# A change to a kernel

A Trainium2 kernel in Tile for eight cores. Each change is traced through the code before it is run; then its result is given, and at the end why.

## The inputs

From the reference program:

~~~python
kernel_name = 'mk_seq_postln_d1_jaxref_r2_9bd3cb'
~~~

The reference program's inputs, by name, type and shape, before any split over the cores:

~~~text
L0_attn_x: bfloat16 [4, 2048, 512]
L0_attn_band_importance: bfloat16 [1, 1024]
L0_attn_Wq: bfloat16 [512, 512]
L0_attn_bq: bfloat16 [512]
L0_attn_Wk: bfloat16 [512, 512]
L0_attn_bk: bfloat16 [512]
L0_attn_Wv: bfloat16 [512, 512]
L0_attn_bv: bfloat16 [512]
L0_attn_Wo: bfloat16 [512, 512]
L0_attn_bo: bfloat16 [512]
L0_attn_gamma: bfloat16 [512]
L0_attn_beta: bfloat16 [512]
L0_ffn_weight: bfloat16 [512, 512]
~~~

## The kernel

This version passes the check below.

~~~python
import numpy as np
from contextlib import ExitStack
from concourse import mybir
import concourse.bass as bass
BF = mybir.dt.bfloat16
F16 = mybir.dt.float16
I32 = mybir.dt.int32
F32 = mybir.dt.float32
ACT = mybir.ActivationFunctionType
OP = mybir.AluOpType
AX = mybir.AxisListType
ET = mybir.EngineType
D = 512
L = 2048
LB = 1024
HG = 4
KT = 16
QBS = [(0, 256), (256, 256), (512, 256), (768, 128), (896, 128)]
SCALE = 1.0 / float(np.sqrt(32.0))
EPS = 1e-5
RND = 192.0
RS = 1.0 / float(np.sqrt(512.0))
def input_shard_spec():
    return {"L0_attn_x": (("core_a", "core_b"), None, None)}
def _hadamard():
    h = np.array([[1.0]])
    while h.shape[0] < D:
        h = np.block([[h, h], [h, -h]])
    return h
class Jobs:
    STEP = 1810
    def __init__(self):
        self.items = []
        self.now = 0
        self.budget = 0
        self.done = set()
        self.dve = 0
        self.bank = 0
        self.holder = None
        self.spent = 0
    def add(self, name, gen, lane=None, cost=525, after=0):
        self.items.append([name, gen, after, lane, cost])
    def _step(self, item, used=0):
        item = self.holder or item
        try:
            pe, evac, *more = next(item[1])
        except StopIteration:
            self.done.add(item[0]); print("JOB", item[0], self.now/1000)
            self.items.remove(item)
            return 0
        self.spent += pe
        if evac is None:
            self.holder = item
            item[4] = pe
            return pe
        self.holder = None
        rest, item[4] = more
        self.dve = max(self.dve, self.now + used + pe) + evac
        if pe:
            self.bank = self.dve + 150
        self.dve += rest
        item[2] = self.dve + 150
        return pe
    def new_step(self, budget):
        self.budget = budget
    def pull(self):
        self.now += self.STEP / 2
        used = 0
        while True:
            lanes, pick, at = set(), None, self.now + used
            if self.holder:
                if self.holder[4] <= self.budget:
                    pick = self.holder
            elif self.dve - at <= 1200:
                for it in self.items:
                    if it[3] is not None and it[3] in lanes:
                        continue
                    if it[2] <= at and (not it[4] or self.bank <= at and it[4] <= self.budget):
                        pick = it
                        break
                    lanes.add(it[3])
            if pick is None:
                break
            pe = self._step(pick, used)
            used += pe
            self.budget -= pe
    def need(self, name):
        while name not in self.done:
            self._step(next(it for it in self.items if it[0] == name))
    def flush(self):
        while self.items:
            self._step(self.items[0])
def kernel(tc, ins, outs):
    nc = tc.nc
    x = ins["L0_attn_x"]
    out = outs[0][:, :, :].flatten_outer_dims().rearrange("(r i p) d -> i p r d", r=8, p=128)
    ident_d = nc.inline_tensor(np.eye(128).astype(mybir.dt.np(BF)), name="ident_c")
    had_d = nc.inline_tensor(_hadamard().astype(mybir.dt.np(F16)), name="hada_c")
    with ExitStack() as st:
        E = st.enter_context
        cst = E(tc.sbuf_pool(name="cst", bufs=1))
        pp = E(tc.sbuf_pool(name="pp", bufs=12))
        wk = E(tc.sbuf_pool(name="wk", bufs=1))
        sm = E(tc.sbuf_pool(name="sm", bufs=4))
        gt = E(tc.sbuf_pool(name="gt", bufs=2))
        S_ps = E(tc.psum_pool(name="S_ps", bufs=3))
        A_ps = E(tc.psum_pool(name="A_ps", bufs=1))
        X_ps = E(tc.psum_pool(name="X_ps", bufs=1))
        E(tc.manual_schedule(engines={ET.PE, ET.Activation, ET.DVE, ET.Pool, ET.SP}))
        V, A, G, T = nc.vector, nc.scalar, nc.gpsimd, nc.tensor
        ident = cst.tile([128, 128], BF, name="ident")
        xr = cst.tile([128, 8, D], BF, name="xr")
        wf = cst.tile([128, 4, D], BF, name="wf")
        mwork = gt.tile([128, 8, D], BF, name="every")
        bcol = cst.tile([128, 3, 4], BF, name="bcol")
        wT = {n: cst.tile([128, 4, D], BF, name="wT_" + n) for n in "kqvof"}
        xT = cst.tile([128, 4, L], BF, name="xT")
        wkey = {"k": "L0_attn_Wk", "q": "L0_attn_Wq", "v": "L0_attn_Wv", "o": "L0_attn_Wo"}
        half = nc.sync.partition_id() % 2
        start = [half * 1024, 1024 - half * 1024]
        def load_wT(n, a, b):
            nc.sync.dma_start_transpose(out=wT[n][:, :, a:b], in_=ins[wkey[n]][a:b, :])
        def load_xT(a, b):
            o, r = a // 1024, a % 1024
            nc.sync.dma_start_transpose(out=xT[:, :, a:b], in_=x[0, bass.ds(start[o] + r, b - a), :])
        nc.scalar.dma_start(out=ident[:], in_=ident_d[:, :])
        wkq = gt.tile([128, 8, D], BF, name="every")
        for i, n in enumerate("kqv"):
            nc.scalar.dma_start(out=wkq[:, i, :], in_=ins[wkey[n]][0:128, :])
        work = mwork[0:1, 0:3, :].rearrange("p a d -> p (a d)")
        nc.gpsimd.dma_start(out=work[:, 0:LB], in_=ins["L0_attn_band_importance"][:, :])
        for i, nm in enumerate(("L0_attn_bk", "L0_attn_bq", "L0_attn_bv")):
            nc.gpsimd.dma_start(out=bcol[:, i, :], in_=ins[nm][:].rearrange("(c p) -> p c", p=128))
        ident16 = cst.tile([128, 128], F16, name="ident16")
        load_xT(0, 256)
        load_xT(256, 512)
        load_xT(512, 1024)
        load_xT(1024, 1536)
        load_xT(1536, 2048)
        for n in "kqv":
            load_wT(n, 128, 512)
        load_wT("o", 0, 512)
        nc.sync.dma_start(out=wf[:], in_=ins["L0_ffn_weight"][:, :].rearrange("(c p) d -> p c d", p=128))
        nc.sync.dma_start(out=xr[:], in_=x[0, bass.ds(start[0], 1024), :].rearrange("(t p) d -> p t d", p=128))
        hada_t = cst.tile([128, 4, D], F16, name="hada_t")
        nc.sync.dma_start(out=hada_t[:], in_=had_d[:, :].rearrange("(c p) d -> p c d", p=128))
        bc = cst.tile([128, 3, D], BF, name="bc")
        gamma, beta, bo_b = bc[:, 0, :], bc[:, 1, :], bc[:, 2, :]
        for i, nm in enumerate(("L0_attn_gamma", "L0_attn_beta", "L0_attn_bo")):
            nc.sync.dma_start(out=bc[:, i, :], in_=ins[nm][:].rearrange("(a d) -> a d", a=1).broadcast_to([128, D]))
        kT = cst.tile([128, HG, L], BF, name="kT")
        qT = cst.tile([128, HG, 1024], BF, name="qT")
        v = cst.tile([128, KT, 16, 33], BF, name="v")
        mcol = cst.tile([128, KT], F32, name="mcol")
        one = cst.tile([1, 1], BF, name="one")
        G.memset(one[:], 1.0)
        G.tensor_copy(ident16[:], ident[:])
        bqk = cst.tile([128, 2, 4], F32, name="bqk")
        wide = [False]
        def side(dt):
            if wide[0]:
                t = S_ps.tile([128, 1024], F32, name="S")
                f = t[:, 0:512]
            else:
                t = X_ps.tile([128, 512], F32, name="side")
                f = t[:, :]
            return f if dt == F32 else f.bitcast(dt)
        def f_tr(oc):
            def g():
                ps = side(BF)
                for c in range(4):
                    T.transpose(ps[:, c * 128:(c + 1) * 128], wf[:, oc, c * 128:(c + 1) * 128], ident[:])
                V.tensor_copy(wT["f"][:, :, oc * 128:(oc + 1) * 128], ps[:, 0:512].rearrange("p (c k) -> p c k", c=4))
                yield 280, 330, 0, 0
            return g()
        def proj_job(n, hg, a, b, act=False):
            dst, bi = (kT, 0) if n == "k" else (qT, 1)
            def g():
                ps = side(F32)[:, 0:b - a]
                for c in range(4):
                    T.matmul(ps, lhsT=wT[n][:, c, hg * 128:(hg + 1) * 128], rhs=xT[:, c, a:b], start=c == 0, stop=c == 3)
                    if c == 1 and b - a == 512:
                        yield 525, None
                if act:
                    A.activation(dst[:, hg, a:b], ps, ACT.Identity, bias=bqk[:, bi, hg:hg + 1])
                else:
                    V.tensor_scalar(dst[:, hg, a:b], ps, bqk[:, bi, hg:hg + 1], None, op0=OP.add)
                yield b - a, 600, 0, 0
            return g()
        def v_job(hg, k4):
            def g():
                ps = side(F32)
                for i in range(4):
                    kt = k4 * 4 + i
                    for c in range(4):
                        T.matmul(ps[:, i * 128:(i + 1) * 128], lhsT=xT[:, c, kt * 128:(kt + 1) * 128], rhs=wT["v"][:, c, hg * 128:(hg + 1) * 128], start=c == 0, stop=c == 3)
                    if i == 1:
                        yield 550, None
                V.tensor_tensor(v[:, k4 * 4:(k4 + 1) * 4, hg * 4:(hg + 1) * 4, 0:32], ps.rearrange("p (i h d) -> p i h d", i=4, h=4),
                                mcol[:, k4 * 4:(k4 + 1) * 4].unsqueeze(2).unsqueeze(3).broadcast_to([128, 4, 4, 32]), op=OP.mult)
                yield 550, 600, 0, 0
            return g()
        keep = mwork[0:1, 5:7, :].rearrange("p a d -> p (a d)")
        def mask_top():
            top = cst.tile([1, 8], BF, name="top8")
            G.memset(work[:, LB:LB + 8], 3.0e38)
            V.max(out=top[:], in_=work[:, 0:LB])
            V.memset(top[:, 3:8], 3.0e38)
            V.match_replace(out=work[:, 0:LB + 8], in_to_replace=top[:], in_values=work[:, 0:LB + 8], imm_value=-3.3e38)
            V.tensor_scalar(keep, work[:, 0:LB], -3.2e38, None, op0=OP.is_gt)
        def mask_job():
            ps = side(F32)
            for kt in range(8):
                T.matmul(ps[:, kt:kt + 1], lhsT=keep[:, kt * 128:(kt + 1) * 128], rhs=one[:], start=True, stop=True)
            mnat = cst.tile([128, 24], F32, name="mnat")
            V.memset(mnat[:], 1.0)
            V.tensor_copy(mnat[:, 0:8], ps[:, 0:8])
            V.tensor_copy(mnat[:, 16:24], ps[:, 0:8])
            hv = V.partition_id() % 2
            V.tensor_copy(mcol[:], mnat[:, bass.ds(hv * 8, 16)])
            G.tensor_copy(v[:, :, :, 32], mcol[:].unsqueeze(2).broadcast_to([128, KT, 16]))
            yield 560, 600, 300, 0
        J = Jobs()
        wide[0] = True
        junk = cst.tile([128, 512], BF, name="junk")
        V.memset(junk[:], 0.0)
        jexp = sm.tile([128, 1], F32, name="jexp")
        A.activation(jexp[:], junk[:, 0:1], ACT.Exp)
        acc = [A_ps.tile([128, 512], F32, name="acc")]
        def warm(n):
            for _ in range(n):
                T.matmul(acc[0][:, 264:512], lhsT=ident[:], rhs=junk[:, 0:248], start=True, stop=True, skip_group_check=True)
        def w_first(i, n):
            ps = side(BF)
            for c in range(4):
                T.transpose(ps[:, c * 128:(c + 1) * 128], wkq[:, i, c * 128:(c + 1) * 128], ident[:])
            A.copy(wT[n][:, :, 0:128], ps[:, 0:512].rearrange("p (c k) -> p c k", c=4))
        for _ in range(5):
            T.matmul(acc[0][:], lhsT=junk[:, 0:128], rhs=junk[:], start=True, stop=True)
        w_first(0, "k")
        w_first(1, "q")
        warm(4)
        G.tensor_copy(bqk[:], bcol[:, 0:2, :])
        mask_top()
        for g in (proj_job("k", 0, 0, 256, True), proj_job("q", 0, 0, 256, True)):
            for _ in g:
                pass
        w_first(2, "v")
        warm(2)
        J.add("k0a", proj_job("k", 0, 256, 512))
        J.done.add("k00")
        J.add("mask", mask_job())
        J.add("v00", v_job(0, 0))
        J.add("k01", proj_job("k", 0, 512, 1024))
        J.add("v01", v_job(0, 1))
        J.add("k02", proj_job("k", 0, 1024, 1536))
        J.add("v02", v_job(0, 2))
        J.add("k03", proj_job("k", 0, 1536, 2048))
        J.add("v03", v_job(0, 3))
        J.add("q0b", proj_job("q", 0, 256, 512))
        J.add("q0c", proj_job("q", 0, 512, 1024))
        for hg in range(1, 4):
            J.add("k%d0" % hg, proj_job("k", hg, 0, 512))
            J.add("q%da" % hg, proj_job("q", hg, 0, 512))
            J.add("v%d0" % hg, v_job(hg, 0))
            for i in range(1, 4):
                J.add("k%d%d" % (hg, i), proj_job("k", hg, i * 512, (i + 1) * 512))
                J.add("v%d%d" % (hg, i), v_job(hg, i))
            J.add("q%dc" % hg, proj_job("q", hg, 512, 1024))
        cb = cst.tile([128, D], F32, name="cb")
        def o_job():
            bvr = wk.tile([128, 4, 128], BF, name="cT0")
            G.tensor_copy(bvr[:], bcol[:, 2, :].unsqueeze(2).broadcast_to([128, 4, 128]))
            ps = side(F32)
            for c in range(4):
                T.matmul(ps, lhsT=bvr[:, c, :], rhs=wT["o"][:, c, :], start=c == 0, stop=c == 3)
            V.tensor_tensor(cb[:], ps, bo_b, op=OP.add)
            yield 1050, 600, 0, 0
        def f_job():
            for oc in range(4):
                wq = wf
                s = sm.tile([128, 4], F32, name="fs")
                V.tensor_reduce(s[:, 0:1], wq[:, oc, :], axis=AX.X, op=OP.add, apply_absolute_value=True)
                V.tensor_scalar(s[:, 1:2], s[:, 0:1], 1.0 / D, 1e-5, op0=OP.mult, op1=OP.max)
                V.tensor_scalar(s[:, 2:3], s[:, 1:2], 0.5, None, op0=OP.mult)
                V.tensor_scalar(s[:, 3:4], s[:, 1:2], -0.5, None, op0=OP.mult)
                a = wk.tile([128, D], BF, name="qq0")
                b = wk.tile([128, D], BF, name="qq1")
                V.tensor_scalar(a[:], wq[:, oc, :], s[:, 2:3], s[:, 1:2], op0=OP.is_gt, op1=OP.mult)
                V.tensor_scalar(b[:], wq[:, oc, :], s[:, 3:4], s[:, 1:2], op0=OP.is_lt, op1=OP.mult)
                V.tensor_tensor(wq[:, oc, :], a[:], b[:], op=OP.subtract)
                yield 0, 0, 2400, 280
                yield from f_tr(oc)
        J.add("o", o_job(), cost=800, after=45000)
        J.add("f", f_job(), cost=0, after=45000)
        ctx = {}
        tail = [False]
        def rstd(mv):
            r = sm.tile([128, 4], F32, name="rstd")
            V.tensor_scalar(r[:, 0:1], mv[:, 1:2], EPS, None, op0=OP.add)
            V.tensor_scalar(r[:, 1:2], mv[:, 1:2], EPS, -0.5, op0=OP.add, op1=OP.mult)
            V.tensor_scalar(r[:, 2:3].bitcast(I32), r[:, 0:1].bitcast(I32), -0.5, float(0x5F3759DF), op0=OP.mult, op1=OP.add)
            for _ in range(2):
                V.scalar_tensor_tensor(r[:, 3:4], r[:, 2:3], r[:, 1:2], r[:, 2:3], op0=OP.mult, op1=OP.mult)
                V.scalar_tensor_tensor(r[:, 2:3], r[:, 3:4], 1.5, r[:, 2:3], op0=OP.add, op1=OP.mult)
            return r[:, 2:3]
        def stats(src, nm):
            s6 = sm.tile([128, 6], F32, name="s6")
            mv = sm.tile([128, 2], F32, name=nm)
            V.bn_stats(out=s6[:], in_=src)
            V.bn_aggr(out=mv[:], in_=s6[:])
            return mv
        def post_job(t, cx, off):
            i = t % 3
            def w(shape, dt, nm):
                return wk.tile(shape, dt, name=nm + str(i))
            xb, xc = w([128, D], F32, "xb"), w([128, D], F32, "xc")
            G.tensor_tensor(xc[:], xr[:, t, :], cb[:], op=OP.add)
            G.tensor_tensor(xb[:], xr[:, t, :], beta, op=OP.add)
            ps = side(BF)
            for c in range(4):
                T.transpose(ps[:, c * 128:(c + 1) * 128], cx[:, off, c * 128:(c + 1) * 128], ident[:])
            cT = w([128, 4, 128], BF, "cT")
            V.tensor_copy(cT[:], ps[:, 0:512].rearrange("p (c k) -> p c k", c=4))
            yield 280, 330, 0, 525
            ps = side(F32)
            for c in range(4):
                T.matmul(ps, lhsT=cT[:, c, :], rhs=wT["o"][:, c, :], start=c == 0, stop=c == 3)
                if c == 1:
                    yield 525, None
            y = w([128, D], F32, "y")
            V.tensor_tensor(y[:], ps, xc[:], op=OP.add)
            mv1 = stats(y[:], "mv1")
            r1 = rstd(mv1)
            yield 525, 600, 2000, 0
            V.scalar_tensor_tensor(y[:], y[:], mv1[:, 0:1], gamma, op0=OP.subtract, op1=OP.mult)
            z = w([128, D], F32, "z")
            V.scalar_tensor_tensor(z[:], y[:], r1, xb[:], op0=OP.mult, op1=OP.add)
            mv2 = stats(z[:], "mv2")
            yield 0, 0, 2100, 0
            r2 = rstd(mv2)
            x1 = w([128, D], F16, "x1")
            V.tensor_scalar(x1[:], z[:], mv2[:, 0:1], r2, op0=OP.subtract, op1=OP.mult)
            yield 0, 0, 1700, 280
            ps = side(F16)
            for c in range(4):
                T.transpose(ps[:, c * 128:(c + 1) * 128], x1[:, c * 128:(c + 1) * 128], ident16[:])
            zT = w([128, 4, 128], F16, "zT")
            V.tensor_copy(zT[:], ps[:, 0:512].rearrange("p (c k) -> p c k", c=4))
            yield 280, 330, 0, 525
            f = sm.tile([128, 4], F32, name="f4")
            ps = side(F32)
            for c in range(4):
                T.matmul(ps, lhsT=zT[:, c, :], rhs=hada_t[:, c, :], start=c == 0, stop=c == 3)
                if c == 1:
                    yield 525, None
            V.tensor_reduce(f[:, 0:1], ps, axis=AX.X, op=OP.max, apply_absolute_value=True)
            V.tensor_scalar(f[:, 1:2], f[:, 0:1], RS, 1e-5, op0=OP.mult, op1=OP.max)
            V.reciprocal(f[:, 2:3], f[:, 1:2])
            V.tensor_scalar(f[:, 2:3], f[:, 2:3], 7.0 * RS, None, op0=OP.mult)
            qq = w([128, D], BF, "qq")
            V.tensor_scalar(qq[:], ps, f[:, 2:3], RND, op0=OP.mult, op1=OP.add)
            V.tensor_scalar(f[:, 3:4], f[:, 1:2], 1.0 / 7.0, None, op0=OP.mult)
            yield 525, 1900, 100, 280
            ps = side(BF)
            for c in range(4):
                T.transpose(ps[:, c * 128:(c + 1) * 128], qq[:, c * 128:(c + 1) * 128], ident[:])
            qTt = w([128, 4, 128], BF, "qTt")
            V.tensor_scalar(qTt[:], ps[:, 0:512].rearrange("p (c k) -> p c k", c=4), RND, 7.0, op0=OP.subtract, op1=OP.min)
            yield 280, 450, 0, 525
            ps = side(F32)
            for c in range(4):
                T.matmul(ps, lhsT=qTt[:, c, :], rhs=wT["f"][:, c, :], start=c == 0, stop=c == 3)
                if c == 1:
                    yield 525, None
            V.scalar_tensor_tensor(y[:], ps, f[:, 3:4], x1[:], op0=OP.mult, op1=OP.add)
            mv3 = stats(y[:], "mv3")
            yield 525, 600, 800, 0
            r3 = rstd(mv3)
            o = w([128, D], BF, "o")
            (V if tail[0] else G).tensor_scalar(o[:], y[:], mv3[:, 0:1], r3, op0=OP.subtract, op1=OP.mult)
            yield 0, 0, 1200, 0
            every = gt.tile([128, 8, D], BF, name="every")
            with tc.collective(replica_groups=[list(range(8))], shared_outs=[every[:]], sems=1) as cc:
                (recv,) = cc.sems
                cc.remote_dma_broadcast_einops(every[:], o[:], remote_sem=recv, repeat="R p f -> S p R f")
                cc.wait_inc(recv, 16, acquire=[every[:]])
            nc.sync.dma_start(out=out[t], in_=every[:])
            yield 0, 0, 0, 0
        order = [(hg, qb) for hg in (0, 1) for qb in (0, 1, 2)] + [(2, 0), (2, 1), (3, 0), (3, 1), (2, 2), (3, 2)] + [(hg, qb) for qb in (3, 4) for hg in range(4)]
        steps = []
        for hg, qb in order:
            nk = 512 // QBS[qb][1]
            for k0 in range(0, KT, nk):
                steps.append((hg, qb, k0, nk))
        P = {}
        def qk(s):
            hg, qb, k0, nk = steps[s]
            q0, qn = QBS[qb]
            if hg == 0 and qb == 0 and k0 < 4:
                if k0 == 2:
                    J.need("k0a")
            else:
                J.need("k%d%d" % (hg, (k0 + nk - 1) // 4))
            if (hg, qb) != (0, 0):
                J.need("q%d%s" % (hg, ("b" if hg == 0 else "a") if q0 + qn <= 512 else "c"))
            Sx = [S_ps.tile([128, 1024], F32, name="S") for _ in range(2)]
            for k in range(nk):
                kt = k0 + k
                for h in range(4):
                    T.matmul(Sx[h // 2][:, (h % 2) * 512 + k * qn:(h % 2) * 512 + (k + 1) * qn], lhsT=kT[32 * h:32 * h + 32, hg, kt * 128:(kt + 1) * 128],
                             rhs=qT[32 * h:32 * h + 32, hg, q0:q0 + qn], start=True, stop=True, tile_position=(32 * h, 0))
            for hh in range(2):
                p = pp.tile([128, 1024], BF, name="p")
                A.activation(p[:], Sx[hh][:], ACT.Exp, scale=SCALE)
                P[s, hh] = p
        def av(s):
            hg, qb, k0, nk = steps[s]
            q0, qn = QBS[qb]
            if k0 == 0 and s:
                acc[0] = A_ps.tile([128, 512], F32, name="acc")
            nq = qn // 128
            a = acc[0][:, 0:nq * 132].rearrange("p (t h d) -> p t h d", t=nq, h=4)
            J.need("v%d%d" % (hg, k0 // 4))
            for k in range(nk):
                kt = k0 + k
                for h in range(4):
                    for t in range(nq):
                        o = (h % 2) * 512 + k * qn + t * 128
                        T.matmul(a[:, t, h, :], lhsT=P[s, h // 2][:, o:o + 128], rhs=v[:, kt, hg * 4 + h, :],
                                 start=kt == 0 and t == 0 and h == 0, stop=kt == KT - 1, skip_group_check=True)
            if k0 + nk < KT and s >= 8:
                lack = 350 - J.spent
                J.spent = 0
                while lack > 0:
                    T.matmul(acc[0][:, 264:512], lhsT=ident[:], rhs=junk[:, 0:248], start=False, stop=True, skip_group_check=True)
                    lack -= 130
            if k0 + nk == KT:
                if hg == 0:
                    ctx[qb] = wk.tile([128, nq, D], BF, name="ctx%d" % qb)
                rc = sm.tile([128, 2, 4], F32, name="rc")
                V.reciprocal(rc[:, 0:nq, :], a[:, :, :, 32])
                V.tensor_tensor(ctx[qb][:, :, hg * 128:(hg + 1) * 128].rearrange("p t (h d) -> p t h d", h=4), a[:, :, :, 0:32],
                                rc[:, 0:nq, :].unsqueeze(3).broadcast_to([128, nq, 4, 32]), op=OP.mult)
                J.dve = max(J.dve, J.now) + 500
                if hg == 3:
                    for t in range(nq):
                        tt = q0 // 128 + t
                        J.add("post%d" % tt, post_job(tt, ctx[qb], t), lane="post%d" % (tt % 3), cost=280)
        N = len(steps)
        nav = 0
        resume = 0
        def lag(s):
            return max(1, 6 - s // 3) if s < 18 else 1
        first = {0: ("k0a", "mask"), 1: ("v00", "k01"), 2: ("v01",), 3: ("k02",), 4: ("v02",), 5: ("k03",), 6: ("v03",)}
        qk(0)
        for n in first.pop(0):
            J.need(n)
        for s in range(N):
            if s == 6:
                wide[0] = False
            if s + 1 < N:
                qk(s + 1)
            for n in first.pop(s + 1, ()):
                J.need(n)
            if s >= 7:
                J.new_step(850)
                J.pull()
            k = 0
            while nav + lag(s) <= s + 1 and k < 2 and s >= resume:
                av(nav)
                if steps[nav][2] + steps[nav][3] == KT:
                    resume = s + 2
                if k:
                    J.budget -= 400
                nav += 1
                k += 1
            if s >= 7:
                J.pull()
        while nav < N:
            av(nav)
            nav += 1
        wide[0] = True
        tail[0] = True
        J.flush()
~~~

## The check

Each version is built for the chip and then run in the instruction-level simulator with its race detector on. The run must end, and the outputs must be finite and agree with the reference within bounds. A version can fail by a data race, a semaphore race, a deadlock, NaN or inf, wrong values, a read of memory that it has not written, or a refusal by the build. The simulator fills memory that was never written with NaN and refuses most reads of bytes that still belong to an earlier tile. Tile gives a tile its slot at its first write; tiles of one tag take their slots in the order in which the code first writes them, while other ready work may be reordered; a deadlock over slots is found when the kernel is built.

## Change 1, to the kernel above

~~~diff
--- before.py
+++ after.py
@@ -32,58 +32,50 @@
     def __init__(self):
         self.items = []
         self.now = 0
-        self.budget = 0
+        self.cur = 0
         self.done = set()
         self.dve = 0
         self.bank = 0
-        self.holder = None
         self.spent = 0
-    def add(self, name, gen, lane=None, cost=525, after=0):
+    def add(self, name, gen, lane=None, cost=1050, after=0):
         self.items.append([name, gen, after, lane, cost])
-    def _step(self, item, used=0):
-        item = self.holder or item
+    def _step(self, item):
         try:
-            pe, evac, *more = next(item[1])
+            pe, evac, rest, item[4] = next(item[1])
         except StopIteration:
             self.done.add(item[0]); print("JOB", item[0], self.now/1000)
             self.items.remove(item)
-            return 0
+            return
         self.spent += pe
-        if evac is None:
-            self.holder = item
-            item[4] = pe
-            return pe
-        self.holder = None
-        rest, item[4] = more
-        self.dve = max(self.dve, self.now + used + pe) + evac
+        self.cur += pe
+        self.dve = max(self.dve, self.cur + 100) + evac
         if pe:
             self.bank = self.dve + 150
         self.dve += rest
         item[2] = self.dve + 150
-        return pe
-    def new_step(self, budget):
-        self.budget = budget
-    def pull(self):
-        self.now += self.STEP / 2
-        used = 0
+    def begin(self, taken):
+        self.now += self.STEP
+        self.cur = self.now + taken
+    def fill(self, limit):
+        end = self.now + limit
         while True:
-            lanes, pick, at = set(), None, self.now + used
-            if self.holder:
-                if self.holder[4] <= self.budget:
-                    pick = self.holder
-            elif self.dve - at <= 1200:
-                for it in self.items:
-                    if it[3] is not None and it[3] in lanes:
-                        continue
-                    if it[2] <= at and (not it[4] or self.bank <= at and it[4] <= self.budget):
-                        pick = it
+            lanes, pick, at = set(), None, end
+            for it in self.items:
+                if it[3] is not None and it[3] in lanes:
+                    continue
+                lanes.add(it[3])
+                if not it[4]:
+                    if it[2] <= end and self.dve - self.cur <= 1000:
+                        pick, at = it, self.cur
                         break
-                    lanes.add(it[3])
+                    continue
+                t = max(self.cur, it[2], self.bank)
+                if t + it[4] <= end and t < at and self.dve - t - it[4] <= 800:
+                    pick, at = it, t
             if pick is None:
                 break
-            pe = self._step(pick, used)
-            used += pe
-            self.budget -= pe
+            self.cur = at
+            self._step(pick)
     def need(self, name):
         while name not in self.done:
             self._step(next(it for it in self.items if it[0] == name))
@@ -179,13 +171,11 @@
                 ps = side(F32)[:, 0:b - a]
                 for c in range(4):
                     T.matmul(ps, lhsT=wT[n][:, c, hg * 128:(hg + 1) * 128], rhs=xT[:, c, a:b], start=c == 0, stop=c == 3)
-                    if c == 1 and b - a == 512:
-                        yield 525, None
                 if act:
                     A.activation(dst[:, hg, a:b], ps, ACT.Identity, bias=bqk[:, bi, hg:hg + 1])
                 else:
                     V.tensor_scalar(dst[:, hg, a:b], ps, bqk[:, bi, hg:hg + 1], None, op0=OP.add)
-                yield b - a, 600, 0, 0
+                yield 2 * (b - a), 600, 0, 0
             return g()
         def v_job(hg, k4):
             def g():
@@ -194,11 +184,9 @@
                     kt = k4 * 4 + i
                     for c in range(4):
                         T.matmul(ps[:, i * 128:(i + 1) * 128], lhsT=xT[:, c, kt * 128:(kt + 1) * 128], rhs=wT["v"][:, c, hg * 128:(hg + 1) * 128], start=c == 0, stop=c == 3)
-                    if i == 1:
-                        yield 550, None
                 V.tensor_tensor(v[:, k4 * 4:(k4 + 1) * 4, hg * 4:(hg + 1) * 4, 0:32], ps.rearrange("p (i h d) -> p i h d", i=4, h=4),
                                 mcol[:, k4 * 4:(k4 + 1) * 4].unsqueeze(2).unsqueeze(3).broadcast_to([128, 4, 4, 32]), op=OP.mult)
-                yield 550, 600, 0, 0
+                yield 1100, 600, 0, 0
             return g()
         keep = mwork[0:1, 5:7, :].rearrange("p a d -> p (a d)")
         def mask_top():
@@ -322,17 +310,15 @@
                 T.transpose(ps[:, c * 128:(c + 1) * 128], cx[:, off, c * 128:(c + 1) * 128], ident[:])
             cT = w([128, 4, 128], BF, "cT")
             V.tensor_copy(cT[:], ps[:, 0:512].rearrange("p (c k) -> p c k", c=4))
-            yield 280, 330, 0, 525
+            yield 280, 330, 0, 1050
             ps = side(F32)
             for c in range(4):
                 T.matmul(ps, lhsT=cT[:, c, :], rhs=wT["o"][:, c, :], start=c == 0, stop=c == 3)
-                if c == 1:
-                    yield 525, None
             y = w([128, D], F32, "y")
             V.tensor_tensor(y[:], ps, xc[:], op=OP.add)
             mv1 = stats(y[:], "mv1")
             r1 = rstd(mv1)
-            yield 525, 600, 2000, 0
+            yield 1050, 600, 2000, 0
             V.scalar_tensor_tensor(y[:], y[:], mv1[:, 0:1], gamma, op0=OP.subtract, op1=OP.mult)
             z = w([128, D], F32, "z")
             V.scalar_tensor_tensor(z[:], y[:], r1, xb[:], op0=OP.mult, op1=OP.add)
@@ -347,13 +333,11 @@
                 T.transpose(ps[:, c * 128:(c + 1) * 128], x1[:, c * 128:(c + 1) * 128], ident16[:])
             zT = w([128, 4, 128], F16, "zT")
             V.tensor_copy(zT[:], ps[:, 0:512].rearrange("p (c k) -> p c k", c=4))
-            yield 280, 330, 0, 525
+            yield 280, 330, 0, 1050
             f = sm.tile([128, 4], F32, name="f4")
             ps = side(F32)
             for c in range(4):
                 T.matmul(ps, lhsT=zT[:, c, :], rhs=hada_t[:, c, :], start=c == 0, stop=c == 3)
-                if c == 1:
-                    yield 525, None
             V.tensor_reduce(f[:, 0:1], ps, axis=AX.X, op=OP.max, apply_absolute_value=True)
             V.tensor_scalar(f[:, 1:2], f[:, 0:1], RS, 1e-5, op0=OP.mult, op1=OP.max)
             V.reciprocal(f[:, 2:3], f[:, 1:2])
@@ -361,21 +345,19 @@
             qq = w([128, D], BF, "qq")
             V.tensor_scalar(qq[:], ps, f[:, 2:3], RND, op0=OP.mult, op1=OP.add)
             V.tensor_scalar(f[:, 3:4], f[:, 1:2], 1.0 / 7.0, None, op0=OP.mult)
-            yield 525, 1900, 100, 280
+            yield 1050, 1900, 100, 280
             ps = side(BF)
             for c in range(4):
                 T.transpose(ps[:, c * 128:(c + 1) * 128], qq[:, c * 128:(c + 1) * 128], ident[:])
             qTt = w([128, 4, 128], BF, "qTt")
             V.tensor_scalar(qTt[:], ps[:, 0:512].rearrange("p (c k) -> p c k", c=4), RND, 7.0, op0=OP.subtract, op1=OP.min)
-            yield 280, 450, 0, 525
+            yield 280, 450, 0, 1050
             ps = side(F32)
             for c in range(4):
                 T.matmul(ps, lhsT=qTt[:, c, :], rhs=wT["f"][:, c, :], start=c == 0, stop=c == 3)
-                if c == 1:
-                    yield 525, None
             V.scalar_tensor_tensor(y[:], ps, f[:, 3:4], x1[:], op0=OP.mult, op1=OP.add)
             mv3 = stats(y[:], "mv3")
-            yield 525, 600, 800, 0
+            yield 1050, 600, 800, 0
             r3 = rstd(mv3)
             o = w([128, D], BF, "o")
             (V if tail[0] else G).tensor_scalar(o[:], y[:], mv3[:, 0:1], r3, op0=OP.subtract, op1=OP.mult)
@@ -429,12 +411,6 @@
                         o = (h % 2) * 512 + k * qn + t * 128
                         T.matmul(a[:, t, h, :], lhsT=P[s, h // 2][:, o:o + 128], rhs=v[:, kt, hg * 4 + h, :],
                                  start=kt == 0 and t == 0 and h == 0, stop=kt == KT - 1, skip_group_check=True)
-            if k0 + nk < KT and s >= 8:
-                lack = 350 - J.spent
-                J.spent = 0
-                while lack > 0:
-                    T.matmul(acc[0][:, 264:512], lhsT=ident[:], rhs=junk[:, 0:248], start=False, stop=True, skip_group_check=True)
-                    lack -= 130
             if k0 + nk == KT:
                 if hg == 0:
                     ctx[qb] = wk.tile([128, nq, D], BF, name="ctx%d" % qb)
@@ -447,11 +423,16 @@
                     for t in range(nq):
                         tt = q0 // 128 + t
                         J.add("post%d" % tt, post_job(tt, ctx[qb], t), lane="post%d" % (tt % 3), cost=280)
+        def warm_keep(s):
+            lack = 700 - J.spent
+            J.spent = 0
+            if steps[s][2] + steps[s][3] < KT:
+                while lack > 0 and J.cur < J.now + 1600:
+                    T.matmul(acc[0][:, 264:512], lhsT=ident[:], rhs=junk[:, 0:248], start=False, stop=True, skip_group_check=True)
+                    lack -= 130
+                    J.cur += 130
         N = len(steps)
         nav = 0
-        resume = 0
-        def lag(s):
-            return max(1, 6 - s // 3) if s < 18 else 1
         first = {0: ("k0a", "mask"), 1: ("v00", "k01"), 2: ("v01",), 3: ("k02",), 4: ("v02",), 5: ("k03",), 6: ("v03",)}
         qk(0)
         for n in first.pop(0):
@@ -463,20 +444,31 @@
                 qk(s + 1)
             for n in first.pop(s + 1, ()):
                 J.need(n)
-            if s >= 7:
-                J.new_step(850)
-                J.pull()
+            J.begin(500)
             k = 0
-            while nav + lag(s) <= s + 1 and k < 2 and s >= resume:
-                av(nav)
-                if steps[nav][2] + steps[nav][3] == KT:
-                    resume = s + 2
-                if k:
-                    J.budget -= 400
-                nav += 1
-                k += 1
-            if s >= 7:
-                J.pull()
+            if s < 8:
+                while nav + 6 - s // 3 <= s + 1 and k < 2:
+                    av(nav)
+                    nav += 1
+                    k += 1
+                J.bank = J.dve = J.cur
+            elif s % 2 == 0:
+                if nav <= s - 5:
+                    av(nav)
+                    nav += 1
+                    J.cur += 420
+                J.fill(1750)
+            else:
+                m = 3 if nav < s - 3 else 2
+                while nav <= s - 2 and k < m:
+                    if k == m - 1:
+                        J.fill(1700 - 420)
+                    av(nav)
+                    nav += 1
+                    k += 1
+                    J.cur += 420
+                warm_keep(nav - 1)
+                J.fill(1750)
         while nav < N:
             av(nav)
             nav += 1
~~~

### Trace

1. The hunks, in order.
 - `Jobs`: `budget` and `holder` go, `cur` arrives, the default cost becomes 1050, `_step` unpacks four values, and `begin`/`fill` replace `new_step`/`pull`.
 - `proj_job`, `v_job` and `post_job`: the mid-job `yield 525, None` goes and costs double. Tag "side" (X_ps, one slot) is touched.
 - `av`: the filler matmuls go. `warm_keep` writes `acc[0][:, 264:512]`.
 - Main loop: a new cadence of `av`, with effects on tag "p" (12 slots) and on the order of jobs.

2. Do all yields fit `pe, evac, rest, item[4] = next(item[1])`? The three two-value yields in `post_job` and those in `proj_job` and `v_job` are all removed. `f_tr`, `f_job`, `o_job` and `mask_job` yield four. No side tile now spans a yield. Closed.

3. Does the new cadence overfill tag "p"? Each step holds two slots, so six steps fit.
 - For s < 8: av(0) at s=4, av(1) at s=5, av(2) and av(3) at s=6, av(4) at s=7. At s=4, `qk(5)` makes steps 0..5 live, which is six. s=5 and s=6 also give six.
 - At s=8, `nav <= 3` is false with nav=5. At s=9, `qk(10)` makes 5..10, six; then m=3 runs av(5), av(6), av(7).
 - Later odd steps run two: nav goes 8 to 10 at s=11, and at most five steps are live.
 - At s=127, nav reaches 126 and the closing loop does 126 and 127. Closed.

4. Does `warm_keep` harm the sums? A group's first matmul has `start=True`. The Trainium skill's PSUM page says this clears the bits over the bank and quadrants; a later write without it overwrites clear columns and adds on set ones. Columns 264:512 lie past nq*132 = 264, and `junk` is zero. A final step of a group is always odd, and the pair's last `av` is odd too, so the guard skips the filler after a final. Closed.

5. Job order now follows `fill`. `o_job` writes `cb` and `wT["o"]` is DMA-loaded; `post_job` opens with `G.tensor_tensor(xc[:], xr[:, t, :], cb[:], op=OP.add)`. Nothing calls `need("o")`. Does `o` always precede post0? That depends on the model clock, which can be run by hand.
 - `begin(500)` gives cur = now+500. An even step has 1250 to the 1750 limit: one 1050 job.
 - On an odd step, cur is 920 at the inner `fill(1280)`, leaving 360, and 1340 later, leaving 410. No 1050 or 800 job fits there; a 280 job does.
 - `o` (cost 800, after 45000) ties in t with earlier list items, and `t < at` is strict, so it waits behind every 1050 job unless t lies in 700..950 on an even step.

6. Running the list. q0b is forced by `need` at s=7. Even steps 8..22: q0c, k10, q1a, v10, k11, v11, k12, v12.
 - At s=23, now = 43440 and end = 45190, so zero-cost `f` starts its 2400 of DVE. At s=24, k13 passes the DVE test (2030 − 1550 = 480 ≤ 800).
 - s=25: `f_tr` at 970. s=26: zero-cost `f` preempts, dve = 3000, and 3000 − 1550 = 1450 > 800 blocks k/v jobs; `o` is blocked too (1700 > 800). The same happens at s=30 and s=34, with v13 at 28, q1c at 32, k20 at 36.
 - s=38..68, even: q2a, v20, k21, v21, k22, v22, k23, v23, q2c, k30, q3a, v30, k31, v31, k32, v32.
 - At s=69 `qk(70)` forces k33; bank falls to about −170 by s=70. s=70: v33. s=72: q3c. On these steps bank never puts t in 700..950, so `o` is still unstarted.

7. At s=73, nav=70. av(70), then av(71), which is (hg 3, qb 0) with k0+nk=16, so post0 and post1 are added with cost 280. There is no filler, so cur=1340.
 - `fill(1750)`: `o` needs 2140 and does not fit. post0: bank is 590 from q3c, t=1340, 1620 ≤ 1750, dve 940. post0 is stepped first.
 - So `cb` is read in program order before any write of it, and `cT` for i=0 is allocated in wk (bufs=1) under the tag "cT" + "0".

8. What follows at s=74? cur=500, bank = 2200 − 1810 = 390. `o` is first in the list, 500+800 ≤ 1750, dve low: it is picked ahead of post0's second stage (tie, strict `<`).
 - `o_job` does `bvr = wk.tile([128, 4, 128], BF, name="cT0")`: the same tag, with one slot, held by post0's `cT`.
 - post0's `cT` is released only after `T.matmul(ps, lhsT=cT[:, c, :], ...)` of its second stage, emitted after `o`'s matmuls on PE.
 - Pool's `G.tensor_copy(bvr[:], ...)` waits for that slot; PE's `lhsT=bvr[:, c, :]` waits for Pool; post0's releasing matmuls stand behind it on PE. `manual_schedule` names PE and Pool, so their order is the code's; the Trainium skill's TensorE page likewise says MATMULs stay in program order. This is a cycle.

9. Would `f` lateness matter as well? `f` ends at s=38, before any post, so `wT["f"]` is written in time. Lanes keep posts of equal t % 3 in order, so their shared wk tags are safe. Both close.

10. Weighing. Two faults share one origin: post0 overtakes `o`. The unwritten `cb` would show as a read of unwritten memory once something runs. The slot cycle on "cT0" is certain for this emitted order and is found while the kernel is built, before any simulated read. The forecast is a deadlock, with the read of `cb` as the rival.

Verdict before the run: it deadlocks (chance of passing: 5 in 100).

### Result

The version deadlocked.

~~~text
concourse.bass_interp.DeadlockException: Deadlock detected!
Tile cT0_3006 (needed by I-3007, InstTensorCopy from kernel.py::261) is waiting for a slot of tag 'cT0' (without tag= or offset=, a tile's tag is its name) of pool 'wk' (bufs=1); all of that tag's slots are held by cT0_2990.
If the tiles on a line above must be live at the same time, raise bufs= for their tag or give some of them another tag.
Core 0, ins I-3009, InstMatmult from kernel.py::264 deadlocked waiting for instruction I-3007, InstTensorCopy from kernel.py::261 to complete in instruction I-3009
Core 0, ins I-3010, InstMatmult from kernel.py::264 deadlocked waiting for instruction I-3007, InstTensorCopy from kernel.py::261 to complete in instruction I-3010
Core 0, ins I-3010, InstMatmult from kernel.py::264 deadlocked waiting for instruction I-3009, InstMatmult from kernel.py::264 to start in instruction I-3010
Core 0, ins I-3011, InstMatmult from kernel.py::264 deadlocked waiting for instruction I-3010, InstMatmult from kernel.py::264 to start in instruction I-3011
Core 0, ins I-3013, InstTensorTensor from kernel.py::265 deadlocked waiting for instruction I-3012, InstMatmult from kernel.py::264 to complete in instruction I-3013
Core 0, ins I-3016, InstMatmult from kernel.py::393 deadlocked waiting for instruction I-3012, InstMatmult from kernel.py::264 to start in instruction I-3016
Core 0, ins I-3017, InstMatmult from kernel.py::393 deadlocked waiting for instruction I-3016, I
~~~

## Trying a fix

Steps 7 and 8 found it: cT0_3006 is `bvr`, written by I-3007 at line 261, and cT0_2990 is post0's `cT`. `o` must finish before any post job exists, so `if hg == 3:` is the place; `f` is equally unguarded there.

~~~diff
--- before.py
+++ after.py
@@ -421,4 +421,6 @@
                 J.dve = max(J.dve, J.now) + 500
                 if hg == 3:
+                    J.need("o")
+                    J.need("f")
                     for t in range(nq):
                         tt = q0 // 128 + t
~~~

`cb` is now written, and `bvr` last used, before post0 takes tag "cT0". `need("f")` should find that job done. Forcing `o` moves `cur` to 2390 at s=73 and shifts later picks, but every side tile lives inside one stage, lanes keep the wk tags in order, and three live posts fit the four sm slots. The remaining risk is a fault that the build stop hid, such as one in the filler or the collectives. Chance of passing: 90 in 100.

The patched version passed the check.

The run confirms that forcing both jobs ahead of the first post passes the check; the patched version was not run on a chip. It cures the fault. By step 9's count `f` has already ended, so `J.need("f")` emits nothing there and no run tested it alone. What it gives up is `fill`'s free choice of where `o` goes: `o` is now emitted whole inside `av(71)`.

## Why change 1 failed

The deciding rule, one slot per tag at `bufs=1`, is in the message: a tile waits for its slot until the holder's last use, and here that use stands later on PE than the waiting job's own matmuls. The old lines had no `need("o")` either. That version passed, so its pull timing must have put `o` before post0; its clock is not recounted here.

On a chip. The build stops while the instructions are being ordered, so no program exists and nothing reaches a chip.

The trace in hindsight. Right cause and right forecast. Step 7 with step 8 decided it, and the recounted clock agrees.

Three small slips leave the finding unchanged. Step 1, "the mid-job `yield 525, None` goes": in `v_job` the removed line is `yield 550, None`. Step 6, "bank falls to about −170 by s=70": `v_job` yields 1100, so after v32 at step 68 `cur` is 1600; the forced k33 yields 1024 and gives `bank` 3474 in that frame, −146 at step 70. Step 7, "bank is 590 from q3c" and "dve 940": q3c also yields 2 * 512 = 1024, not 1050, so they are 564 and 914; post0's t stays 1340.

The result settles the rivalry in step 10: the build stopped on the slots before any read of `cb`. The read of unwritten `cb` was in the failing version's order too, and it is absent in the patched version, where `o` is complete before any post job is added.

To carry over. When a change re-times a generator-driven job queue, check that every job whose output a later job reads is emitted ahead of it, and that no job takes a single-slot tag while another job holds it across a `yield`. A call of `need` or a shared lane can guarantee such an order; the model clock gives it only for the timing at hand. Look in particular for helper jobs that borrow a tag name such as `cT0` from the jobs they must precede.
